# A change to a kernel

A Trainium2 kernel in Tile for eight cores. Each change is traced through the code before it is run; then its result is given, and at the end why.

## The kernel

This version passes the check below.

~~~python
import concourse.bass as bass
import concourse.tile as tile
from concourse import mybir
from concourse.libnrt import (
    PhysicalAddress,
    get_dma_mask_from_physical,
    logical_to_physical_core_id,
)
from concourse.masks import make_identity
BF = mybir.dt.bfloat16
F32 = mybir.dt.float32
F32R = mybir.dt.float32r
ALU = mybir.AluOpType
ACTF = mybir.ActivationFunctionType
AX = mybir.AxisListType
POOL = mybir.EngineType.Pool
def input_shard_spec():
    bat = ("core_a", "core_b")
    all8 = ("core_a", "core_b", "hbm")
    return {
        "x": (bat, "hbm", None),
        "ctx_1024": (bat, None, None),
        "L0_ffn_W": (all8, None),
        "L0_ffn_lora_A": (all8, None, None),
        "L0_ffn_lora_B": (None, all8, None),
        "L0_ffn_gate_w": (all8, None),
    }
def _bcast(ap, n):
    return ap.rearrange("(o d) -> o d", o=1).to_broadcast([128, n])
def kernel(tc, ins, outs):
    nc = tc.nc
    out = outs[0]
    x, ctx = ins["x"], ins["ctx_1024"]
    FW = 146
    PB = 8 * FW
    PAY = PB + 128
    pieces = [(lt, 512 * j, 512) for lt in range(3) for j in range(2)]
    pieces += [(3, 0, 512), (3, 512, 256), (3, 768, 256)]
    NP = len(pieces)
    with (
        tc.sbuf_pool(name="const", bufs=1) as cp,
        tc.sbuf_pool(name="work", bufs=2) as wp,
        tc.sbuf_pool(name="small", bufs=4) as sp,
        tc.psum_pool(name="pst", bufs=2) as pst,
        tc.psum_pool(name="psm", bufs=2) as psm,
    ):
        KT = cp.tile([128, 1024], F32R, name="KT")
        PT_own = [cp.tile([128, 2, 8, 128], BF, name=f"PT_own{i}") for i in range(2)]
        PT_sib = [cp.tile([128, 2, 8, 128], BF, name=f"PT_sib{i}") for i in range(2)]
        pay = cp.tile([128, PAY], BF, name="pay")
        WT = cp.tile([128, 8, PAY], BF, name="WT")
        ots = [cp.tile([128, pieces[i][2]], BF, name=f"ot{i}") for i in range(NP)]
        recv = [cp.tile([128, 7, pieces[i][2]], BF, name=f"recv{i}") for i in range(NP)]
        nc.scalar.preload_act_table_set("natural_log_exp_and_others")
        ctx_sb = cp.tile([128, 8, 512], BF, name="ctx_sb")
        ctx_v = ctx.rearrange("b (t p) c -> p (b t) c", p=128)
        wqk = cp.tile([128, 2, 512], BF, name="wqk")
        bqk = cp.tile([128, 2], BF, name="bqk")
        gts = cp.tile([128, 2], BF, name="gts")
        x_sb = cp.tile([128, 4, 1024], BF, name="x_sb")
        W_sb = cp.tile([128, 1024], BF, name="W_sb")
        ag = cp.tile([17, 1024], BF, name="ag")
        lb = cp.tile([128, 8, 16], BF, name="lb")
        b_sb = cp.tile([128, 1024], BF, name="b_sb")
        gb_sb = cp.tile([128, 8], BF, name="gb_sb")
        ident = cp.tile([128, 128], BF, name="ident")
        warm = cp.tile([128, 512], BF, name="warm")
        eps = cp.tile([128, 1], F32, name="eps")
        iota8 = cp.tile([128, 8], F32, name="iota8")
        bg = cp.tile([128, 1024], F32, name="bg")
        x1 = [cp.tile([128, 1024], F32, name=f"x1_{i}") for i in range(4)]
        wT = cp.tile([128, 2, 4, 128], BF, name="wT")
        cT = cp.tile([128, 4, 4, 256], BF, name="cT")
        QT = cp.tile([128, 512], F32R, name="QT")
        bqf = cp.tile([128, 2], F32, name="bqf")
        th = cp.tile([128, 2], F32, name="th")
        ng1 = cp.tile([128, 1], F32, name="ng1")
        xT = cp.tile([128, 4, 8, 128], BF, name="xT")
        pay_f = pay[:, 0:PB].rearrange("p (q f) -> p q f", q=8)
        nc.scalar.dma_start(wqk[:, 0], ins["L0_xattn_Wk"][:, :])
        for i in range(4):
            nc.sync.dma_start(ctx_sb[:, 2 * i : 2 * i + 2], ctx_v[:, 2 * i : 2 * i + 2])
        nc.scalar.dma_start(wqk[:, 1], ins["L0_xattn_Wq"][:, :])
        make_identity(nc, ident[:])
        with nc.allow_non_contiguous_dma("bias columns"):
            nc.gpsimd.dma_start(bqk[:, 0:1], ins["L0_xattn_bk"].rearrange("(d o) -> d o", o=1))
            nc.gpsimd.dma_start(bqk[:, 1:2], ins["L0_xattn_bq"].rearrange("(d o) -> d o", o=1))
        nc.gpsimd.dma_start(gts[:, 0:1], _bcast(ins["g_xattn"], 1))
        nc.gpsimd.dma_start(gts[:, 1:2], _bcast(ins["g_ffn"], 1))
        nc.gpsimd.dma_start(lb[:], ins["L0_ffn_lora_B"].rearrange("e o r -> o e r"))
        nc.gpsimd.dma_start(b_sb[:], _bcast(ins["L0_ffn_b"], 1024))
        nc.gpsimd.dma_start(gb_sb[:], _bcast(ins["L0_ffn_gate_b"], 8))
        x_v = x.rearrange("b (t p) c -> p (b t) c", p=128)
        nc.sync.dma_start(x_sb[:, 0:2], x_v[:, 0:2])
        nc.sync.dma_start(W_sb[:], ins["L0_ffn_W"][:, :])
        nc.sync.dma_start(ag[0:16], ins["L0_ffn_lora_A"].rearrange("e r d -> (e r) d"))
        nc.sync.dma_start(ag[16:17], ins["L0_ffn_gate_w"][:, :])
        nc.sync.dma_start(x_sb[:, 2:4], x_v[:, 2:4])
        pid_sp = nc.sync.partition_id()
        nc.vector.memset(warm[:], 0.0)
        nc.vector.memset(eps[:], 1e-5)
        nc.vector.memset(pay_f[:, :, 145:146], 0.0)
        order = {mybir.EngineType.PE, mybir.EngineType.Activation, mybir.EngineType.DVE, POOL, mybir.EngineType.SP}
        with (
            tc.collective(
                replica_groups=[list(range(8))],
                shared_outs=[WT[:]] + [t[:] for t in PT_sib] + [t[:] for t in recv],
                sems=4 + NP,
            ) as cc,
            tc.manual_schedule(engines=order),
        ):
            s_w, s_p0, s_p1, s_l = cc.sems[:4]
            s_out = cc.sems[4:]
            def route(arm, t):
                me = arm.logical % 8
                ph = logical_to_physical_core_id(
                    arm.logical - me + t, arm.node_id_4, trn_type="TRN2"
                )
                pa = PhysicalAddress.from_phys(ph, node_id=arm.node_id_4)
                return pa, get_dma_mask_from_physical(arm.pa.phys, ph)
            def send_sib(dst, src, sem):
                counts = set()
                for arm in tc.SwitchCoreId([POOL]):
                    pa, mask = route(arm, (arm.logical % 8) ^ 1)
                    cc.remote_dma(
                        dst, src, remote_sem=sem, pid=pa.pnc, routing_id=pa.rid, dma_engine_mask=mask
                    )
                    counts.add(mask.bit_count())
                (n,) = counts
                return n
            def send_out(i, src):
                for arm in tc.SwitchCoreId([POOL]):
                    me = arm.logical % 8
                    if me == 0:
                        total = 0
                        for r in range(1, 8):
                            ph = logical_to_physical_core_id(
                                arm.logical + r, arm.node_id_4, trn_type="TRN2"
                            )
                            total += get_dma_mask_from_physical(ph, arm.pa.phys).bit_count()
                        cc.wait_inc(s_out[i], total, acquire=[recv[i][:]])
                    else:
                        pa, mask = route(arm, 0)
                        cc.remote_dma(
                            recv[i][:, me - 1],
                            src,
                            remote_sem=s_out[i],
                            pid=pa.pnc,
                            routing_id=pa.rid,
                            dma_engine_mask=mask,
                            local_sem=s_l,
                        )
                        if i == NP - 1:
                            cc.wait_inc(
                                s_l,
                                NP * mask.bit_count(),
                                acquire_for_writing=[t[:] for t in ots],
                                block_collective=True,
                            )
            h_dve = nc.vector.partition_id() % 2
            h_pe = nc.tensor.partition_id() % 2
            wps = psm.tile([128, 512], F32, name="mm")
            for i in range(6):
                nc.tensor.matmul(wps[:], warm[:, 0:128], warm[:], start=True, stop=True)
            def w_t(j):
                pw = pst.tile([128, 4, 128], BF, name="tp")
                for c in range(4):
                    nc.tensor.transpose(pw[:, c], wqk[:, j, c * 128 : (c + 1) * 128], ident[:])
                nc.vector.tensor_copy(wT[:, j], pw[:])
            def c_t(g):
                for h in range(2):
                    pc = pss.tile([128, 2, 2, 128], BF, name="ct")
                    for t in range(2):
                        for c in range(2):
                            cc_ = (2 * h + c) * 128
                            nc.tensor.transpose(pc[:, c, t], ctx_sb[:, 2 * g + t, cc_ : cc_ + 128], ident[:])
                    src = pc[:].rearrange("p c t n -> p c (t n)")
                    if h == 0:
                        nc.vector.tensor_copy(cT[:, g, 0:2], src)
                    else:
                        nc.scalar.copy(cT[:, g, 2:4], src)
            def proj(pk, j, src, dst, g):
                for c in range(4):
                    nc.tensor.matmul(pk[:], wT[:, j, c], src(c), start=(c == 0), stop=(c == 3))
                d = dst[:, g * 256 : (g + 1) * 256]
                if g % 2 == 0:
                    nc.vector.tensor_scalar(
                        out=d, in0=pk[:], scalar1=bqf[:, j : j + 1], scalar2=None, op0=ALU.add
                    )
                else:
                    nc.scalar.activation(d, pk[:], ACTF.Identity, bias=bqf[:, j : j + 1], scale=1.0)
            def proj_k(g):
                pk = psm.tile([128, 256], F32, name="mm")
                proj(pk, 0, lambda c: cT[:, g, c], KT, g)
            def proj_q(g):
                pk = pst.tile([128, 256], F32, name="tp")
                proj(pk, 1, lambda c: cT[:, bass.ds(h_pe * 2 + g, 1), c], QT, g)
            with tc.psum_pool(name="pss", bufs=4, reuse_waits="tile") as pss:
                w_t(0)
                c_t(0)
                c_t(1)
                nc.vector.tensor_copy(bqf[:], bqk[:])
                w_t(1)
                proj_k(0)
                proj_k(1)
                c_t(2)
                c_t(3)
                proj_k(2)
                proj_k(3)
                proj_q(0)
                proj_q(1)
            nc.scalar.activation(th[:], gts[:], ACTF.Exp, scale=2.0)
            nc.vector.tensor_scalar_add(th[:], th[:], 1.0)
            nc.vector.reciprocal(th[:], th[:])
            nc.vector.tensor_scalar(out=th[:], in0=th[:], scalar1=-2.0, scalar2=1.0, op0=ALU.mult, op1=ALU.add)
            nc.vector.tensor_scalar(out=ng1[:], in0=th[:, 0:1], scalar1=-1.0, scalar2=None, op0=ALU.mult)
            def x_t(j, u):
                pt = psm.tile([128, 2, 4, 128], BF, name="mm")
                for t in range(2):
                    for k in range(4):
                        c0 = 512 * j + 128 * k
                        nc.tensor.transpose(pt[:, t, k], x_sb[:, 2 * u + t, c0 : c0 + 128], ident[:])
                return pt
            def x_e(j, u, pt, eng):
                dst = xT[:, 2 * u : 2 * u + 2, 4 * j : 4 * j + 4]
                if eng == 0:
                    nc.vector.tensor_copy(dst, pt)
                else:
                    nc.scalar.copy(dst, pt)
            def pay_w():
                pwt = pst.tile([128, 8, 128], BF, name="tp")
                for q in range(8):
                    nc.tensor.transpose(pwt[:, q], W_sb[:, q * 128 : (q + 1) * 128], ident[:])
                nc.scalar.activation(pay_f[:, :, 0:128], pwt[:], ACTF.Copy, scale=th[:, 1:2])
            def pay_t():
                pag = pst.tile([128, 8, 18], BF, name="tp")
                for q in range(8):
                    nc.tensor.transpose(pag[:, q, 0:17], ag[:, q * 128 : (q + 1) * 128], ident[0:17, 0:17])
                plb = pst.tile([128, 128], BF, name="tp")
                nc.tensor.transpose(plb[:], lb[:].rearrange("p e r -> p (e r)"), ident[:])
                return pag, plb
            def pay_send(pag, plb):
                nc.vector.tensor_copy(pay_f[:, :, 128:145], pag[:, :, 0:17])
                nc.vector.tensor_scalar(
                    out=pay[:, PB:PAY], in0=plb[:], scalar1=th[:, 1:2], scalar2=None, op0=ALU.mult
                )
                return cc.remote_dma_broadcast_einops(
                    WT[:], pay[:], remote_sem=s_w, repeat="R p f -> S p R f"
                )
            def xm_mm(lt, j, pm, gs=(0, 1)):
                PT = (PT_own, PT_sib)[j]
                for g in gs:
                    for k in range(8):
                        nc.tensor.matmul(
                            pm[:, g * 256 : (g + 1) * 256].rearrange("p (a b) -> p a b", a=2),
                            xT[:, lt, k],
                            PT[g][:, :, k],
                            start=(k == 0),
                            stop=(k == 7),
                        )
            with tc.psum_pool(name="psb", bufs=2, reuse_waits="tile") as psb:
                pes, Ps, dgs, pts = {}, {}, {}, {}
                def e_mm(qt):
                    pe = psb.tile([128, 2, 512], F32, name="big")
                    pes[qt] = pe
                    for j in range(2):
                        nc.tensor.matmul(
                            pe[:, j],
                            QT[:, qt * 128 : (qt + 1) * 128],
                            KT[:, j * 512 : (j + 1) * 512],
                            start=True,
                            stop=True,
                        )
                def soft(qt):
                    pe = pes[qt]
                    nm = sp.tile([128, 1], F32, name="nm")
                    nc.vector.tensor_reduce(out=nm[:], in_=pe[:], axis=AX.XY, op=ALU.max, negate=True)
                    P = wp.tile([128, 1024], BF, name="P")
                    sm = sp.tile([128, 1], F32, name="sm")
                    nc.scalar.activation(
                        P[:], pe[:].rearrange("p a b -> p (a b)"), ACTF.Exp, bias=nm[:], scale=1.0, accum_out=sm[:]
                    )
                    Ps[qt] = P
                    dgs[qt] = sm
                def diag(qt):
                    sc = sp.tile([128, 1], F32, name="sc")
                    nc.vector.reciprocal(sc[:], dgs[qt][:])
                    dg = sp.tile([128, 128], BF, name="dg")
                    nc.vector.tensor_scalar(
                        out=dg[:], in0=ident[:], scalar1=sc[:], scalar2=th[:, 0:1], op0=ALU.mult, op1=ALU.mult
                    )
                    dgs[qt] = dg
                def p_t(qt):
                    for hf in range(2):
                        pt = pst.tile([128, 4, 128], F32, name="tp")
                        pts[qt, hf] = pt
                        for k in range(4):
                            kk = 4 * hf + k
                            nc.tensor.matmul(
                                pt[:, k], Ps[qt][:, kk * 128 : (kk + 1) * 128], dgs[qt][:], start=True, stop=True
                            )
                def p_e(qt, hf, eng):
                    dst = PT_own[qt // 2][:, qt % 2, 4 * hf : 4 * hf + 4]
                    if eng == 0:
                        nc.vector.tensor_copy(dst, pts[qt, hf][:])
                    else:
                        nc.scalar.copy(dst, pts[qt, hf][:])
                x0 = x_t(0, 0)
                e_mm(0)
                e_mm(1)
                pay_w()
                plds = pay_t()
                x_e(0, 0, x0[:], 1)
                soft(0)
                soft(1)
                n_w = pay_send(*plds)
                x0 = x_t(1, 0)
                diag(0)
                e_mm(2)
                p_t(0)
                p_e(0, 0, 1)
                soft(2)
                e_mm(3)
                diag(1)
                p_e(0, 1, 0)
                p_t(1)
                p_e(1, 0, 1)
                p_e(1, 1, 1)
                soft(3)
                n_p = send_sib(PT_sib[0][:], PT_own[0][:], s_p0)
                xu = psb.tile([128, 2, 2, 4, 128], BF, name="big")
                for j in range(2):
                    for t in range(2):
                        for k in range(4):
                            c0 = 512 * j + 128 * k
                            nc.tensor.transpose(xu[:, j, t, k], x_sb[:, 2 + t, c0 : c0 + 128], ident[:])
                diag(2)
                x_e(1, 0, x0[:], 0)
                p_t(2)
                diag(3)
                p_e(2, 0, 0)
                p_e(2, 1, 1)
                p_t(3)
                p_e(3, 0, 1)
                p_e(3, 1, 0)
                send_sib(PT_sib[1][:], PT_own[1][:], s_p1)
                x_e(0, 1, xu[:, 0], 1)
                x_e(1, 1, xu[:, 1], 0)
            nc.gpsimd.iota(
                iota8[:], [[1, 8]], base=0, channel_multiplier=0, allow_small_or_imprecise_dtypes=True
            )
            nc.gpsimd.tensor_scalar(
                out=bg[:], in0=b_sb[:], scalar1=th[:, 1:2], scalar2=0.0, op0=ALU.mult, op1=ALU.add
            )
            cc.wait_inc(s_p0, n_p, acquire=[PT_sib[0][:]])
            cc.wait_inc(s_p1, n_p, acquire=[PT_sib[1][:]])
            cc.wait_inc(s_w, n_w, acquire=[WT[:]])
            def stats(src, tag):
                st = sp.tile([128, 2, 6], F32, name="st" + tag)
                for j in range(2):
                    nc.vector.bn_stats(st[:, j], src[:, 512 * j : 512 * j + 512])
                mv = sp.tile([128, 2], F32, name="mv" + tag)
                nc.vector.bn_aggr(mv[:], st[:].rearrange("p a b -> p (a b)"))
                rs = sp.tile([128, 1], F32, name="rs" + tag)
                nc.scalar.activation(rs[:], mv[:, 1:2], ACTF.Ln, bias=eps[:], scale=1.0)
                nc.scalar.activation(rs[:], rs[:], ACTF.Exp, scale=-0.5)
                return mv, rs
            xrs, xnb, st1, x1bs, X1Ts, pxas, xgTs = {}, {}, {}, {}, {}, {}, {}
            xmv = {}
            def x_stats(lt):
                xmv[lt], xrs[lt] = stats(x_sb[:, lt], "x")
            def xm_ev(lt, j, pm):
                cols = bass.ds(h_dve * 512 if j == 0 else 512 - h_dve * 512, 512)
                nc.vector.scalar_tensor_tensor(
                    out=x1[lt][:, cols], in0=pm[:], scalar=xrs[lt][:], in1=x_sb[:, lt, cols], op0=ALU.mult, op1=ALU.add
                )
            def xm(lt, j):
                pm = psm.tile([128, 512], F32, name="mm")
                xm_mm(lt, j, pm)
                xm_ev(lt, j, pm)
            def ln(lt):
                mv, rs = stats(x1[lt][:], "1")
                nm = sp.tile([128, 1], F32, name="nm1")
                nc.vector.tensor_scalar(out=nm[:], in0=mv[:, 0:1], scalar1=-1.0, scalar2=None, op0=ALU.mult)
                nc.scalar.activation(nm[:], nm[:], ACTF.Copy, scale=rs[:])
                nb = sp.tile([128, 1], F32, name="nb")
                nc.vector.tensor_scalar(
                    out=nb[:], in0=xmv[lt][:, 0:1], scalar1=xrs[lt][:], scalar2=ng1[:], op0=ALU.mult, op1=ALU.mult
                )
                xnb[lt] = nb
                x1n = wp.tile([128, 1024], BF, name="x1n")
                x1b = cp.tile([128, 1024], F32, name=f"x1b{lt}")
                st1[lt] = (x1n, rs, nm)
                x1bs[lt] = x1b
                norm(lt, 0)
            def norm(lt, j):
                x1n, rs, nm = st1[lt]
                cols = slice(512 * j, 512 * j + 512)
                nc.scalar.activation(x1n[:, cols], x1[lt][:, cols], ACTF.Identity, bias=nm[:], scale=rs[:])
            def addb(lt):
                nc.gpsimd.tensor_tensor(out=x1bs[lt][:], in0=x1[lt][:], in1=bg[:], op=ALU.add)
            def x1_t(lt):
                pt = pst.tile([128, 8, 128], BF, name="tp")
                for k in range(8):
                    nc.tensor.transpose(pt[:, k], st1[lt][0][:, k * 128 : (k + 1) * 128], ident[:])
                X1T = wp.tile([128, 8, 128], BF, name="X1T")
                nc.scalar.copy(X1T[:], pt[:])
                X1Ts[lt] = X1T
            def xa(lt):
                pxa = pso.tile([128, 8, 17], F32, name="pxa", bufs=1)
                for k in range(8):
                    nc.tensor.matmul(
                        pxa[:], X1Ts[lt][:, k], WT[:, :, k * FW + 128 : k * FW + 145], start=(k == 0), stop=(k == 7)
                    )
                lg = sp.tile([128, 8], F32, name="lg")
                nc.vector.tensor_tensor(out=lg[:], in0=pxa[:, :, 16], in1=gb_sb[:], op=ALU.add)
                m8 = sp.tile([128, 8], F32, name="m8")
                i8 = sp.tile([128, 8], mybir.dt.uint32, name="i8")
                nc.vector.max_with_indices(m8[:], i8[:], lg[:])
                i2 = sp.tile([128, 2], F32, name="i2")
                nc.vector.tensor_copy(i2[:], i8[:, 0:2])
                e = sp.tile([128, 1], F32, name="e")
                nc.scalar.activation(e[:], m8[:, 0:1], ACTF.Exp, bias=m8[:, 1:2], scale=-1.0)
                gb = sp.tile([128, 8], F32, name="gb")
                nc.vector.tensor_scalar(
                    out=gb[:], in0=iota8[:], scalar1=i2[:, 1:2], scalar2=e[:], op0=ALU.is_equal, op1=ALU.mult
                )
                ga = sp.tile([128, 8], F32, name="ga")
                nc.vector.scalar_tensor_tensor(
                    out=ga[:], in0=iota8[:], scalar=i2[:, 0:1], in1=gb[:], op0=ALU.is_equal, op1=ALU.add
                )
                den = sp.tile([128, 1], F32, name="den")
                nc.vector.tensor_scalar_add(den[:], e[:], 1.0)
                nc.vector.reciprocal(den[:], den[:])
                xg = sp.tile([128, 8, 16], BF, name="xg")
                nc.vector.scalar_tensor_tensor(
                    out=xg[:], in0=pxa[:, :, 0:16], scalar=den[:],
                    in1=ga[:].unsqueeze(2).to_broadcast([128, 8, 16]), op0=ALU.mult, op1=ALU.mult,
                )
                xgTs[lt] = xg
            def xg_t(lt):
                pg = pst.tile([128, 128], BF, name="tp")
                nc.tensor.transpose(pg[:], xgTs[lt][:].rearrange("p e r -> p (e r)"), ident[:])
                xgT = sp.tile([128, 128], BF, name="xgT")
                nc.vector.tensor_copy(xgT[:], pg[:])
                xgTs[lt] = xgT
            pos = {}
            def w_mm(i):
                lt, c0, cw = pieces[i]
                r0, nr = c0 // 128, cw // 128
                po = pso.tile([128, 512], F32, name="po")
                pov = po[:, 0:cw].rearrange("p (a b) -> p a b", a=nr)
                for k in range(8):
                    nc.tensor.matmul(
                        pov, X1Ts[lt][:, k], WT[:, r0 : r0 + nr, k * FW : k * FW + 128], start=(k == 0), stop=False
                    )
                pos[i] = (po, pov)
            def w_out(i):
                lt, c0, cw = pieces[i]
                r0, nr = c0 // 128, cw // 128
                po, pov = pos[i]
                nc.tensor.matmul(pov, xgTs[lt][:], WT[:, r0 : r0 + nr, PB:PAY], start=False, stop=True)
                ot = ots[i]
                nc.vector.scalar_tensor_tensor(
                    out=ot[:], in0=po[:, 0:cw], scalar=xnb[lt][:], in1=x1bs[lt][:, c0 : c0 + cw],
                    op0=ALU.add, op1=ALU.add,
                )
                send_out(i, ot[:])
                ov = out.rearrange("b (h t p) c -> t p (b h) c", h=2, p=128)[lt]
                cols = slice(c0, c0 + cw)
                nc.sync.dma_start(ov[:, 0, cols], ot[:], cond=(pid_sp == 0))
                nc.sync.dma_start(ov[:, 1:8, cols], recv[i][:], cond=(pid_sp == 0))
            with tc.psum_pool(name="pso", bufs=3, reuse_waits="tile") as pso:
                x_stats(0)
                xm(0, 0)
                x_stats(1)
                xm(1, 0)
                x_stats(2)
                xm(2, 0)
                x_stats(3)
                xm(0, 1)
                ln(0)
                norm(0, 1)
                addb(0)
                xm(1, 1)
                ln(1)
                addb(1)
                xm(3, 0)
                x1_t(0)
                norm(1, 1)
                xm(2, 1)
                xa(0)
                w_mm(0)
                ln(2)
                addb(2)
                x1_t(1)
                xg_t(0)
                w_out(0)
                w_mm(1)
                w_out(1)
                xa(1)
                norm(2, 1)
                w_mm(2)
                x1_t(2)
                xg_t(1)
                w_out(2)
                xm(3, 1)
                ln(3)
                addb(3)
                w_mm(3)
                w_out(3)
                xa(2)
                norm(3, 1)
                w_mm(4)
                x1_t(3)
                xg_t(2)
                w_out(4)
                w_mm(5)
                w_out(5)
                xa(3)
                w_mm(6)
                w_mm(7)
                xg_t(3)
                w_out(6)
                w_out(7)
                w_mm(8)
                w_out(8)
~~~

## The check

Each version is built for the chip and then run in the instruction-level simulator with its race detector on. The run must end, and the outputs must be finite and agree with the reference within bounds. A version can fail by a data race, a semaphore race, a deadlock, NaN or inf, wrong values, a read of memory that it has not written, or a refusal by the build. The simulator fills memory that was never written with NaN and refuses most reads of bytes that still belong to an earlier tile. Tile gives a tile its slot at its first write; tiles of one tag take their slots in the order in which the code first writes them, while other ready work may be reordered; a deadlock over slots is found when the kernel is built.

## Change 1, to the kernel above

~~~diff
--- before.py
+++ after.py
@@ -35,7 +35,7 @@
     PB = 8 * FW
     PAY = PB + 128
     pieces = [(lt, 512 * j, 512) for lt in range(3) for j in range(2)]
-    pieces += [(3, 0, 512), (3, 512, 256), (3, 768, 256)]
+    pieces += [(3, 256 * j, 256) for j in range(4)]
     NP = len(pieces)
     with (
         tc.sbuf_pool(name="const", bufs=1) as cp,
@@ -80,11 +80,11 @@
         nc.scalar.dma_start(wqk[:, 0], ins["L0_xattn_Wk"][:, :])
         for i in range(4):
             nc.sync.dma_start(ctx_sb[:, 2 * i : 2 * i + 2], ctx_v[:, 2 * i : 2 * i + 2])
+        with nc.allow_non_contiguous_dma("bias columns"):
+            nc.scalar.dma_start(bqk[:, 0:1], ins["L0_xattn_bk"].rearrange("(d o) -> d o", o=1))
+            nc.scalar.dma_start(bqk[:, 1:2], ins["L0_xattn_bq"].rearrange("(d o) -> d o", o=1))
         nc.scalar.dma_start(wqk[:, 1], ins["L0_xattn_Wq"][:, :])
         make_identity(nc, ident[:])
-        with nc.allow_non_contiguous_dma("bias columns"):
-            nc.gpsimd.dma_start(bqk[:, 0:1], ins["L0_xattn_bk"].rearrange("(d o) -> d o", o=1))
-            nc.gpsimd.dma_start(bqk[:, 1:2], ins["L0_xattn_bq"].rearrange("(d o) -> d o", o=1))
         nc.gpsimd.dma_start(gts[:, 0:1], _bcast(ins["g_xattn"], 1))
         nc.gpsimd.dma_start(gts[:, 1:2], _bcast(ins["g_ffn"], 1))
         nc.gpsimd.dma_start(lb[:], ins["L0_ffn_lora_B"].rearrange("e o r -> o e r"))
@@ -158,10 +158,10 @@
                                 block_collective=True,
                             )
             h_dve = nc.vector.partition_id() % 2
-            h_pe = nc.tensor.partition_id() % 2
             wps = psm.tile([128, 512], F32, name="mm")
             for i in range(6):
                 nc.tensor.matmul(wps[:], warm[:, 0:128], warm[:], start=True, stop=True)
+            h_pe = nc.tensor.partition_id() % 2
             def w_t(j):
                 pw = pst.tile([128, 4, 128], BF, name="tp")
                 for c in range(4):
@@ -228,22 +228,23 @@
                 else:
                     nc.scalar.copy(dst, pt)
             def pay_w():
-                pwt = pst.tile([128, 8, 128], BF, name="tp")
+                pwt = psm.tile([128, 8, 128], BF, name="mm")
                 for q in range(8):
                     nc.tensor.transpose(pwt[:, q], W_sb[:, q * 128 : (q + 1) * 128], ident[:])
-                nc.scalar.activation(pay_f[:, :, 0:128], pwt[:], ACTF.Copy, scale=th[:, 1:2])
+                return pwt
             def pay_t():
-                pag = pst.tile([128, 8, 18], BF, name="tp")
+                pt = pst.tile([128, 272], BF, name="tp")
+                pag = pt[:, 0:144].rearrange("p (q f) -> p q f", q=8)
                 for q in range(8):
                     nc.tensor.transpose(pag[:, q, 0:17], ag[:, q * 128 : (q + 1) * 128], ident[0:17, 0:17])
-                plb = pst.tile([128, 128], BF, name="tp")
-                nc.tensor.transpose(plb[:], lb[:].rearrange("p e r -> p (e r)"), ident[:])
-                return pag, plb
-            def pay_send(pag, plb):
-                nc.vector.tensor_copy(pay_f[:, :, 128:145], pag[:, :, 0:17])
+                nc.tensor.transpose(pt[:, 144:272], lb[:].rearrange("p e r -> p (e r)"), ident[:])
+                return pag, pt[:, 144:272]
+            def pay_send(pwt, pag, plb):
                 nc.vector.tensor_scalar(
-                    out=pay[:, PB:PAY], in0=plb[:], scalar1=th[:, 1:2], scalar2=None, op0=ALU.mult
-                )
+                    out=pay_f[:, :, 0:128], in0=pwt[:], scalar1=th[:, 1:2], scalar2=None, op0=ALU.mult
+                )
+                nc.scalar.copy(pay_f[:, :, 128:145], pag[:, :, 0:17])
+                nc.scalar.activation(pay[:, PB:PAY], plb, ACTF.Copy, scale=th[:, 1:2])
                 return cc.remote_dma_broadcast_einops(
                     WT[:], pay[:], remote_sem=s_w, repeat="R p f -> S p R f"
                 )
@@ -306,17 +307,17 @@
                     else:
                         nc.scalar.copy(dst, pts[qt, hf][:])
                 x0 = x_t(0, 0)
+                x_e(0, 0, x0[:], 1)
                 e_mm(0)
                 e_mm(1)
-                pay_w()
+                pwt = pay_w()
                 plds = pay_t()
-                x_e(0, 0, x0[:], 1)
                 soft(0)
                 soft(1)
-                n_w = pay_send(*plds)
                 x0 = x_t(1, 0)
                 diag(0)
                 e_mm(2)
+                n_w = pay_send(pwt, *plds)
                 p_t(0)
                 p_e(0, 0, 1)
                 soft(2)
@@ -369,6 +370,18 @@
             xmv = {}
             def x_stats(lt):
                 xmv[lt], xrs[lt] = stats(x_sb[:, lt], "x")
+            def x_stats_act(lt):
+                mv = sp.tile([128, 2], F32, name="mva")
+                scr = wp.tile([128, 1024], BF, name="x1n")
+                nc.scalar.activation(scr[:], x_sb[:, lt], ACTF.Copy, scale=-1.0 / 1024, accum_out=mv[:, 1:2])
+                ss = sp.tile([128, 1], F32, name="ss")
+                scr = wp.tile([128, 1024], BF, name="x1n")
+                nc.scalar.activation(scr[:], x_sb[:, lt], ACTF.Square, bias=mv[:, 1:2], scale=1.0, accum_out=ss[:])
+                rs = sp.tile([128, 1], F32, name="rsa")
+                nc.scalar.activation(rs[:], ss[:], ACTF.Ln, bias=eps[:], scale=1.0 / 1024)
+                nc.scalar.activation(rs[:], rs[:], ACTF.Exp, scale=-0.5)
+                nc.scalar.activation(mv[:, 0:1], mv[:, 1:2], ACTF.Copy, scale=-1.0)
+                xmv[lt], xrs[lt] = mv, rs
             def xm_ev(lt, j, pm):
                 cols = bass.ds(h_dve * 512 if j == 0 else 512 - h_dve * 512, 512)
                 nc.vector.scalar_tensor_tensor(
@@ -445,16 +458,17 @@
                 nc.vector.tensor_copy(xgT[:], pg[:])
                 xgTs[lt] = xgT
             pos = {}
-            def w_mm(i):
+            def w_mm(i, ks=range(8)):
                 lt, c0, cw = pieces[i]
                 r0, nr = c0 // 128, cw // 128
-                po = pso.tile([128, 512], F32, name="po")
-                pov = po[:, 0:cw].rearrange("p (a b) -> p a b", a=nr)
-                for k in range(8):
+                if ks[0] == 0:
+                    po = pso.tile([128, 512], F32, name="po")
+                    pos[i] = (po, po[:, 0:cw].rearrange("p (a b) -> p a b", a=nr))
+                for k in ks:
                     nc.tensor.matmul(
-                        pov, X1Ts[lt][:, k], WT[:, r0 : r0 + nr, k * FW : k * FW + 128], start=(k == 0), stop=False
+                        pos[i][1], X1Ts[lt][:, k], WT[:, r0 : r0 + nr, k * FW : k * FW + 128],
+                        start=(k == 0), stop=False,
                     )
-                pos[i] = (po, pov)
             def w_out(i):
                 lt, c0, cw = pieces[i]
                 r0, nr = c0 // 128, cw // 128
@@ -472,56 +486,60 @@
                 nc.sync.dma_start(ov[:, 1:8, cols], recv[i][:], cond=(pid_sp == 0))
             with tc.psum_pool(name="pso", bufs=3, reuse_waits="tile") as pso:
                 x_stats(0)
+                x_stats(1)
+                x_stats_act(2)
+                x_stats_act(3)
                 xm(0, 0)
-                x_stats(1)
                 xm(1, 0)
-                x_stats(2)
                 xm(2, 0)
-                x_stats(3)
                 xm(0, 1)
                 ln(0)
                 norm(0, 1)
                 addb(0)
+                xm(3, 0)
                 xm(1, 1)
                 ln(1)
                 addb(1)
-                xm(3, 0)
                 x1_t(0)
                 norm(1, 1)
                 xm(2, 1)
                 xa(0)
                 w_mm(0)
+                xg_t(0)
+                x1_t(1)
                 ln(2)
                 addb(2)
-                x1_t(1)
-                xg_t(0)
                 w_out(0)
+                norm(2, 1)
                 w_mm(1)
                 w_out(1)
                 xa(1)
-                norm(2, 1)
                 w_mm(2)
                 x1_t(2)
+                w_mm(3, range(0, 2))
                 xg_t(1)
                 w_out(2)
                 xm(3, 1)
                 ln(3)
                 addb(3)
-                w_mm(3)
+                w_mm(3, range(2, 8))
                 w_out(3)
                 xa(2)
                 norm(3, 1)
                 w_mm(4)
                 x1_t(3)
+                w_mm(5, range(0, 3))
                 xg_t(2)
                 w_out(4)
-                w_mm(5)
+                xa(3)
+                w_mm(5, range(3, 8))
                 w_out(5)
-                xa(3)
                 w_mm(6)
-                w_mm(7)
                 xg_t(3)
                 w_out(6)
+                w_mm(7)
                 w_out(7)
                 w_mm(8)
                 w_out(8)
+                w_mm(9)
+                w_out(9)
~~~

### Trace

1. The hunks, in order:
- `pieces`: lt 3 is cut into four 256-column pieces, so NP goes from 9 to 10. This touches `ots`, `recv`, `sems=4 + NP` and the `s_l` total.
- The `bqk` loads move from the gpsimd queue to the scalar queue.
- `h_pe` is read after the warm-up matmuls.
- `pay_w` uses psm tag "mm" and returns its tile. `pay_t` packs both results into one pst "tp" tile. `pay_send` evicts all three, one on DVE and two on ACT.
- `x_e(0, 0)` moves up and `pay_send` moves after `e_mm(2)`.
- `x_stats_act` is new: tags "mva", "ss", "rsa" in sp and "x1n" in wp.
- `w_mm` takes `ks`.
- The tail is reordered: `xm(3, 0)` earlier, split `w_mm(3)` and `w_mm(5)`, and a piece 9.

2. Pieces. Indices 0..5 cover lt 0..2. Indices 6..9 are (3,0), (3,256), (3,512), (3,768), each 256 wide. For i=7, r0=2 and nr=2, so `WT[:, 2:4, ...]` and x1b columns 256:512 are used. For i=9, r0=6 and columns 768:1024 are used. All 1024 columns are written once. There are 14 semaphores. `s_l` gets one mask count per piece, ten in all, and the wait at `i == NP - 1` asks `NP * mask.bit_count()`. That wait sits in `w_out(9)`, the last call, so counts agree. Each `s_out[i]` has its own total from seven senders. Nothing is left over.

3. `bqk`. Does the HWDGE queue refuse this copy? The Trainium skill's DMA page ties casts to the gpsimd path. `wqk`, `x_sb` and `ag` are already filled as BF over HWDGE queues from the same input set, and `ots` goes out uncast as BF; a bias of another dtype is not indicated, though its dtype is not printed. The non-contiguous permission still wraps both copies, and `bqf` still reads after both. Only that small doubt stays.

4. `h_pe` is first used inside `proj_q`, called much later; the Python name exists by then. Closed.

5. psm slots (2), in order of first write: wps, four pk, x_t(0,0), pwt, x_t(1,0), then the xm tiles. Does x_t(1,0) stall for ever? It takes the slot of x_t(0,0), freed by ACT `x_e(0, 0, x0[:], 1)`, ahead of `soft(0)` on ACT and needing only the transposes. xm(0,0) takes the slot of pwt, freed by the DVE `tensor_scalar` after `diag(0)`. xm(1,0) follows `x_e(1, 0, ...)` on DVE. No cycle. pwt is 8*128*2 = 2048 bytes, exactly one bank.

6. pst slots (2): w_t(0), w_t(1), proj_q(0), proj_q(1), the packed pt, p_t(0,0), p_t(0,1). p_t(0,1) needs pt freed by the two ACT reads in `pay_send`. ACT order is x_e(0,0), exp 0, exp 1, the pag copy, the plb activation, p_e(0,0). Those reads need only PE work before x_t(1,0). `e_mm(2)` on PE waits for the first "big" slot, freed by exp 0. DVE has reduce 0, reduce 1, diag(0), the pwt eviction, reduce 2; diag(0) needs exp 0 only. Every wait points backwards.

7. The packed bank. pag takes columns 0:144, q step 18 (36 bytes, 4-aligned). A 17-wide transpose writes pairs and zeroes the slot after it, column 17 of its own group; q=7 ends at 143. plb starts at byte 288, aligned, with an even count. Can one transpose damage another? They overwrite and never accumulate, as the Trainium skill's PSUM page states, so cleared bits do no harm. The 17-row and 128-row transposes both start at row 0, so they are not disjoint row tiles. ACT alone reads the bank after both. Column 17 is not read.

8. `pay`. Bytes 0:128 of each q-group's elements come from DVE, 128:145 and PB:PAY from ACT, 145 from the early memset. The broadcast reads all of it and Tile tracks both writers. `th` is final before. ACT reading PSUM with a [128,1] scale is a legal form. Complete.

9. `x_stats_act`. The Copy sums -x/1024, so mv[:,1:2] = -mean. Square with that bias sums (x-mean)^2 into ss. Ln takes ss/1024 + eps, then Exp with -0.5 gives rstd; mv[:,0:1] = +mean. `ln` reads `xmv[lt][:, 0:1]`, which matches `bn_aggr`'s layout. Accumulators are F32, and accum_out without a prior memset is used for `sm` as well, whose value feeds the softmax divisor. Values agree.

10. "x1n" slots (2): scr for lt 2 twice, lt 3 twice, then x1n(0) to x1n(3). scr has no reader, so it is released after its own write on ACT. x1n(2) is written in ln(2), after x1_t(0) on PE; x1n(3) in ln(3), after x1_t(1). norm(2,1) precedes x1_t(2), and norm(3,1) precedes x1_t(3). Every half is written before its transposes.

11. X1T (2): x1_t(2) replaces X1T(0), whose last reader w_mm(1) is earlier on PE. x1_t(3) replaces X1T(1), whose last reader is w_mm(3, 2..7), issued before w_mm(4). No reader is left behind.

12. "po" (3 slots): po0, po1, po2, po3 opened by k=0,1 after w_out(0). po5 takes po2's slot after w_out(2). po6 follows w_out(3), po9 follows w_out(6). Does the split break accumulation? k=0 alone has start, and the k sets 0..1 with 2..7, and 0..2 with 3..7, cover eight. Between them only xg_t, xm or xa write, in other tiles and banks. pxa (1 slot): xa(3) waits for DVE reads of xa(2), which are earlier on DVE.

13. "tp" in the tail: x1_t0 A, xg0 B, x1_t1 A, x1_t2 B, xg1 A, x1_t3 B, xg2 A, xg3 B. Each slot's eviction is called before the next user. `xrs[3]` is ready before the moved xm(3,0).

14. Space per partition, 32-byte padding. Large const tiles up to xT come to 176672 bytes; x1b adds 16384 and work 12288, giving 205344. The old small tags make 1440*4 = 5760, giving 211104. The new mva, ss, rsa add 384: 211488 against about 212,800. ots and recv are unchanged in sum. About 1,300 bytes stay free.

15. Pool order on core 0: addb(3) sits behind the waits of pieces 0..2, but other cores' sends of those do not depend on core 0's later work. No circle.

16. Forecast: no fault found. The riskiest new access is the packed pt tile, closed by its early ACT readers in `pay_send`. The remaining doubts are the thin SBUF margin and the bias dtype on the scalar queue. A pass is expected.

Verdict before the run: it passes the check (chance of passing: 84 in 100).

### Result

The version passed the check.

## Why change 1 passed

A near version deadlocked:

~~~text
concourse.bass_interp.DeadlockException: Deadlock detected!
Tile tp_377 (needed by I-378, InstMatmult from kernel.py::300) is waiting for a slot of tag 'tp' (without tag= or offset=, a tile's tag is its name) of pool 'pst' (bufs=2); all of that tag's slots are held by tp_340, tp_349.
If the tiles on a line above must be live at the same time, raise bufs= for their tag or give some of them another tag.
Core 0, ins I-379, InstMatmult from kernel.py::300 deadlocked waiting for instruction I-378, InstMatmult from kernel.py::300 to start in instruction I-379
[cut]
~~~

From that version to this one:

~~~diff
--- before.py
+++ after.py
@@ -234,10 +234,10 @@
                 return pwt
             def pay_t():
-                pag = pst.tile([128, 8, 18], BF, name="tp")
+                pt = pst.tile([128, 272], BF, name="tp")
+                pag = pt[:, 0:144].rearrange("p (q f) -> p q f", q=8)
                 for q in range(8):
                     nc.tensor.transpose(pag[:, q, 0:17], ag[:, q * 128 : (q + 1) * 128], ident[0:17, 0:17])
-                plb = pst.tile([128, 128], BF, name="tp")
-                nc.tensor.transpose(plb[:], lb[:].rearrange("p e r -> p (e r)"), ident[:])
-                return pag, plb
+                nc.tensor.transpose(pt[:, 144:272], lb[:].rearrange("p e r -> p (e r)"), ident[:])
+                return pag, pt[:, 144:272]
             def pay_send(pwt, pag, plb):
                 nc.vector.tensor_scalar(
@@ -245,5 +245,5 @@
                 )
                 nc.scalar.copy(pay_f[:, :, 128:145], pag[:, :, 0:17])
-                nc.scalar.activation(pay[:, PB:PAY], plb[:], ACTF.Copy, scale=th[:, 1:2])
+                nc.scalar.activation(pay[:, PB:PAY], plb, ACTF.Copy, scale=th[:, 1:2])
                 return cc.remote_dma_broadcast_einops(
                     WT[:], pay[:], remote_sem=s_w, repeat="R p f -> S p R f"
@@ -318,7 +318,7 @@
                 diag(0)
                 e_mm(2)
+                n_w = pay_send(pwt, *plds)
                 p_t(0)
                 p_e(0, 0, 1)
-                n_w = pay_send(pwt, *plds)
                 soft(2)
                 e_mm(3)
~~~

The place most easily broken was the pair of 'tp' slots in `pst` at `p_t(0)`. The kernel runs under `tc.manual_schedule(engines=order)`, so each engine keeps code order.

In the near version `pag` and `plb` were two 'tp' tiles and filled both slots. Their readers, `nc.scalar.copy(pay_f[:, :, 128:145], ...)` and the `plb` activation, came after `p_e(0, 0, 1)` on ACT. That eviction waits for the matmuls of `p_t(0)`, whose tile waits for a slot. The message shows this: tp_377, needed by the matmul I-378, waits while tp_340 and tp_349 hold all of bufs=2. By the hunk headers, line 300 of the message is the matmul in `p_t`, so tp_377 is the first tile of `p_t(0)`. tp_340 and tp_349 stand nine numbers apart, which fits `pag`, its eight transposes and then `plb`. Tile finds this while building, so nothing reaches a chip.

Here `pt = pst.tile([128, 272], BF, name="tp")` leaves the other slot, last held by `proj_q(1)`, for the first tile. `n_w = pay_send(pwt, *plds)` before `p_t(0)` puts both ACT reads ahead of `p_e(0, 0, 1)`. By the code either edit alone would likely break the cycle; not run. The original kernel also had two tiles, but called `pay_send` before `p_t(0)`. That a tile takes its slot at its first write is stated in the check; it gives the slot up only after its last access, and the message shows both slots still held.

The trace in hindsight. Step 6 decided it: it lists the ACT order with both payload reads before `p_e(0,0)`.

Two steps are false. Step 12, "only xg_t, xm or xa write": `w_out(2)` also runs between the halves of `w_mm(3)`, and `w_out(4)` between those of `w_mm(5)`; each matmul goes to its own po tile, so the sums survive. Step 15, "sits behind the waits of pieces 0..2": a default `cc.wait_inc` executes nothing and holds no engine; later accesses to the acquired `recv[i]` wait. Step 8 also says bytes where it counts elements of `pay`; its ranges are right.

Recounted: 14 semaphores, 211488 of about 212,800 bytes, about 1,300 free. The pass settles, for the check, the SBUF margin and step 3's open dtype, which rested on an unprinted line.

To carry over. When an eviction helper is moved under a manual schedule, count the live tiles of its tag at the next matmul that needs a slot, and check that their readers stand before that matmul's own eviction on the same engine.
